# A change to a kernel

A Trainium2 kernel in Tile. Each change is traced through the code before it is run; then its result is given, and at the end why.

## The reference

~~~python
import numpy as np
import jax
import jax.numpy as jnp
def _softmax(x, axis=-1):
    return jax.nn.softmax(x, axis=axis)
def _gelu(x):
    return jax.nn.gelu(x, approximate=True)
def _silu(x):
    return jax.nn.silu(x)
def _sigmoid(x):
    return jax.nn.sigmoid(x)
def _layernorm(x, axis=-1, eps=1e-5):
    m = jnp.mean(x, axis=axis, keepdims=True)
    v = jnp.var(x, axis=axis, keepdims=True)
    return (x - m) / jnp.sqrt(v + eps)
def _scatter_add(tgt, idx, src, axis=0):
    return tgt.at[idx].add(src)
def _segment_sum(src, seg, n):
    return jax.ops.segment_sum(src, seg, n)
kernel_name = 'mk_adj_preln_d2_adj_512_dbc679'
def setup_inputs(seed: int = 0):
    np.random.seed(seed)
    _w = jnp.asarray
    def _rec_inputs():
        import jax
        import jax.numpy as jnp
        _gk = jax.random.key(seed)
        x = -0.0002928 + 1 * jax.random.normal(jax.random.fold_in(_gk, 1), (4096, 512), jnp.float32)
        _a = jax.random.bernoulli(jax.random.fold_in(_gk, 2), 0.0078125, (4096, 4096))
        _a = jnp.logical_or(_a, jnp.swapaxes(_a, -1, -2))
        _a = jnp.logical_or(_a, jnp.eye(4096, dtype=bool))
        _af = _a.astype(jnp.float32)
        _af = _af * jax.random.uniform(jax.random.fold_in(_gk, 3), (4096, 4096), jnp.float32, 0.05, 5.41998)
        adj = _af
        return x, adj
    x, adj = _rec_inputs()
    def _L0_gnn_setup():
        import jax, jax.numpy as jnp
        import numpy as np
        N = 8192
        D = 512
        key = jax.random.key(seed)
        ks = jax.random.split(key, 6)
        s = 1.0 / np.sqrt(D)
        return {'x': jax.random.normal(ks[0], (N, D), jnp.float32), 'spatial_encoding': jax.random.normal(ks[1], (N, N), jnp.float32), 'edge_encoding': jax.random.normal(ks[2], (N, N), jnp.float32), 'Wq': jax.random.normal(ks[3], (D, D), jnp.float32) * s, 'bq': jnp.zeros((D,), jnp.float32), 'Wk': jax.random.normal(ks[4], (D, D), jnp.float32) * s, 'bk': jnp.zeros((D,), jnp.float32), 'Wv': jax.random.normal(ks[5], (D, D), jnp.float32) * s, 'bv': jnp.zeros((D,), jnp.float32)}
    _L0_gnn_all = _L0_gnn_setup()
    _L0_gnn_in = {k: v for k, v in _L0_gnn_all.items() if k in ('Wq', 'bq', 'Wk', 'bk', 'Wv', 'bv', )}
    del _L0_gnn_all
    def _L1_gnn_setup():
        import jax, jax.numpy as jnp
        import numpy as np
        N, IN_DIM, OUT_DIM, NHEAD = (4096, 512, 64, 8)
        LK_ALPHA = 0.2
        EPS = 1e-06
        NEG_FILL = -32768.0
        key = jax.random.key(seed)
        kx, kw, ka1, ka2, kg = jax.random.split(key, 5)
        x = jax.random.normal(kx, (N, IN_DIM), dtype=jnp.float32)
        lim_w = 1.414 * np.sqrt(6.0 / (IN_DIM + OUT_DIM * NHEAD))
        W = jax.random.uniform(kw, (IN_DIM, OUT_DIM * NHEAD), minval=-lim_w, maxval=lim_w, dtype=jnp.float32)
        lim_a = 1.414 * np.sqrt(6.0 / (OUT_DIM + NHEAD))
        a1 = jax.random.uniform(ka1, (OUT_DIM, NHEAD), minval=-lim_a, maxval=lim_a, dtype=jnp.float32)
        a2 = jax.random.uniform(ka2, (OUT_DIM, NHEAD), minval=-lim_a, maxval=lim_a, dtype=jnp.float32)
        adj = (jax.random.uniform(kg, (N, N)) < 0.05).astype(jnp.float32)
        adj = jnp.maximum(adj, jnp.eye(N, dtype=jnp.float32))
        graph = adj
        mask = adj.astype(bool)
        a_ln = jnp.ones((OUT_DIM,), dtype=jnp.float32)
        b_ln = jnp.zeros((OUT_DIM,), dtype=jnp.float32)
        return {'x': x, 'graph': graph, 'mask': mask, 'W': W, 'a1': a1, 'a2': a2, 'a_ln': a_ln, 'b_ln': b_ln}
    _L1_gnn_all = _L1_gnn_setup()
    _L1_gnn_in = {k: v for k, v in _L1_gnn_all.items() if k in ('W', 'a1', 'a2', 'a_ln', 'b_ln', )}
    del _L1_gnn_all
    return {
        "x": x,
        "adj": adj,
        "L0_gnn_Wq": _L0_gnn_in["Wq"],
        "L0_gnn_bq": _L0_gnn_in["bq"],
        "L0_gnn_Wk": _L0_gnn_in["Wk"],
        "L0_gnn_bk": _L0_gnn_in["bk"],
        "L0_gnn_Wv": _L0_gnn_in["Wv"],
        "L0_gnn_bv": _L0_gnn_in["bv"],
        "L1_gnn_W": _L1_gnn_in["W"],
        "L1_gnn_a1": _L1_gnn_in["a1"],
        "L1_gnn_a2": _L1_gnn_in["a2"],
        "L1_gnn_a_ln": _L1_gnn_in["a_ln"],
        "L1_gnn_b_ln": _L1_gnn_in["b_ln"],
    }
def reference(x, adj, L0_gnn_Wq, L0_gnn_bq, L0_gnn_Wk, L0_gnn_bk, L0_gnn_Wv, L0_gnn_bv, L1_gnn_W, L1_gnn_a1, L1_gnn_a2, L1_gnn_a_ln, L1_gnn_b_ln):
    import jax
    import jax.numpy as jnp
    def _L0_gnn_ref(x, spatial_encoding, edge_encoding, Wq, bq, Wk, bk, Wv, bv):
        import jax, jax.numpy as jnp
        import numpy as np
        N = 8192
        D = 512
        q = x @ Wq.T + bq
        k = x @ Wk.T + bk
        v = x @ Wv.T + bv
        scale = 1.0 / jnp.sqrt(jnp.asarray(q.shape[-1], q.dtype))
        a = q @ k.T * scale + spatial_encoding + edge_encoding
        attn = jax.nn.softmax(a, axis=-1)
        return attn @ v
    def _L1_gnn_ref(x, graph, mask, W, a1, a2, a_ln, b_ln):
        import jax, jax.numpy as jnp
        import numpy as np
        N, IN_DIM, OUT_DIM, NHEAD = (4096, 512, 64, 8)
        LK_ALPHA = 0.2
        EPS = 1e-06
        NEG_FILL = -32768.0
        n = x.shape[0]
        nX = (x @ W).reshape(n, NHEAD, OUT_DIM).transpose(1, 0, 2)
        mean = nX.mean(-1, keepdims=True)
        std = jnp.std(nX, axis=-1, ddof=1, keepdims=True)
        nX = a_ln * (nX - mean) / (std + EPS) + b_ln
        at1 = jnp.einsum('kno,ok->kn', nX, a1)[:, :, None]
        at2 = jnp.einsum('kno,ok->kn', nX, a2)[:, :, None]
        kg = at1 + at2.transpose(0, 2, 1)
        kg = jax.nn.leaky_relu(kg, negative_slope=LK_ALPHA)
        kg = kg * graph[None, :, :]
        mg = jnp.where(mask[None, :, :], kg, NEG_FILL)
        attention = jax.nn.softmax(mg, axis=-1)
        y = attention @ nX + nX
        y = y.transpose(1, 0, 2).reshape(n, NHEAD * OUT_DIM)
        return jax.nn.elu(y)
    h = jnp.maximum(_layernorm(x, axis=-1), 0.0)
    x = x + _L0_gnn_ref(h, adj, adj, L0_gnn_Wq, L0_gnn_bq, L0_gnn_Wk, L0_gnn_bk, L0_gnn_Wv, L0_gnn_bv)
    h = jnp.maximum(_layernorm(x, axis=-1), 0.0)
    x = x + _L1_gnn_ref(h, adj, adj, L1_gnn_W, L1_gnn_a1, L1_gnn_a2, L1_gnn_a_ln, L1_gnn_b_ln)
    return x
~~~

## The kernel

This version passes the check below. Parts that the changes do not touch are left out, as marked.

~~~python
import math
from contextlib import ExitStack
import concourse.bass as bass
import concourse.tile as tile
from concourse import mybir
from concourse.bass import ts
from concourse.masks import make_identity
from concourse._compat import with_exitstack
F32 = mybir.dt.float32
BF16 = mybir.dt.bfloat16
AF = mybir.ActivationFunctionType
ALU = mybir.AluOpType
# ... lines 13 to 15 left out
P = 128
N = 4096
D = 512
NH = 8
HD = 64
NB = N // P
SB = 4
NS = NB // SB
# ... lines 24 to 29 left out
LOWEST = -3.0e38
GC = 512
NI = N // GC
HG = 4
# ... lines 34 to 86 left out
):
    nc = tc.nc
    seq = tc.keep_in_program_order
# ... lines 90 to 94 left out
    const = ctx.enter_context(tc.tile_pool(name="const", bufs=1))
    dram = ctx.enter_context(tc.tile_pool(name="dram", bufs=1, space=DRAM))
    ident = const.tile([P, P], F32, name="ident")
    make_identity(nc, ident)
    ident_b = const.tile([P, P], BF16, name="ident_b")
    nc.vector.tensor_copy(ident_b, ident)
    mhalf = const.tile([P, SB * NH], F32, name="mhalf")
    nc.vector.memset(mhalf, -0.5)
    at2m = const.tile([P, NB, NH], F32, name="at2m")
    HB = HD + 1
    back = const.tile([P, 2, HB], F32, name="back")
# ... lines 106 to 109 left out
    h_d = dram.tile([NS, P, KC, GC], F32, name="h_d")
    s_d = dram.tile([NS, P, 4, KC // 2, 2, P], F32, name="s_d")
    q_d = dram.tile([NI, P, KC, GC], F32, name="q_d")
    t_d = dram.tile([NI, P, 4, KC // 2, GC // 2], F32, name="t_d")
    x1_d = dram.tile([NI, 2, P, 2, SB, P], F32, name="x1_d")
    gT_d = dram.tile([NB, P, N], F32, name="gT_d")
    nT_d = dram.tile([NB, P, N], BF16, name="nT_d")
    z2_d = dram.tile([P, 2, N], BF16, name="z2_d")
    z1_d = dram.tile([P, 2, N], BF16, name="z1_d")
    nX_d = dram.tile([NB, P, D], F32, name="nX_d")
    own_d = dram.tile([NI, 2, P, 2, SB, P], F32, name="own_d")
    u4_d = dram.tile([NB, NH, P], F32, name="u4_d")
    at2_d = dram.tile([NB, P, NH], F32, name="at2_d")
    def store_block(queue, ap, ic, b, rows):
        for g in range(2):
            seq(queue.dma_start(
                out=ap[ic, g, :, :, b, :],
                in_=rows[:, ts(g, 2 * P)].rearrange("p (f d) -> p f d", d=P),
            ))
    def inverse_root(engine, pool, v, n, name):
# ... lines 130 to 134 left out
        seq(engine.tensor_scalar(w, w, -0.5, 1.5, ALU.mult, ALU.add))
        seq(engine.tensor_mul(r, r, w))
        return r
    def means(pool, rows, name):
        st = pool.tile([P, SB, 6], F32, name=f"{name}st", tag=f"{name}st", bufs=2)
        mv = pool.tile([P, SB, 2], F32, name=f"{name}mv", tag=f"{name}mv", bufs=2)
        for b in range(SB):
            seq(nc.vector.bn_stats(st[:, b, :], rows[b]))
# ... lines 143 to 146 left out
    bln2_sb = const.tile([P, HD], F32, name="bln2_sb")
    at_b = const.tile([P, 2, NH], F32, name="at_b")
    coef = const.tile([P, SB, 2, 2, 2], F32, name="coef")
    parts = const.tile([P, SB, 4, HG, 32], BF16, name="parts")
    def over_heads(t):
        return t.unsqueeze(1).to_broadcast([P, NH, HD])
    def over_dims(t):
        return t.unsqueeze(2).to_broadcast([P, NH, HD])
    def attention_vectors(prod):
        for t, a in ((aa[0], a1T), (aa[1], a2T)):
            seq(nc.scalar.dma_start(
                out=t.rearrange("p h e -> p (h e)"), in_=a[None, :].to_broadcast([P, D])
            ))
        for t, a in ((aln_sb, a_ln), (bln2_sb, b_ln)):
            seq(nc.scalar.dma_start(out=t, in_=a[None, :].to_broadcast([P, HD])))
        prod = prod.rearrange("p (h e) -> p h e", e=HD)
        for e in range(2):
            seq(nc.vector.tensor_scalar_mul(aa[e], aa[e], SLOPE))
# ... lines 165 to 171 stand in the diff
        seq(nc.vector.memset(parts[:, :, 0:2, :, 3:6], 1.0))
        seq(nc.vector.memset(parts[:, :, 2:4, :, 0:3], 1.0))
        seq(nc.vector.memset(back, 0.0))
        mine = const.tile([P, 2], F32, name="mine")
        lastm = const.tile([P, 1], F32, name="lastm")
        seq(nc.vector.tensor_scalar_mul(lastm, aln_sb[:, HF : HF + 1], -1.0))
        for e in range(2):
            block = ident[:, e * HD : e * HD + HF]
            seq(nc.vector.tensor_mul(back[:, e, 0:HF], block, aln_sb[:, 0:HF]))
            seq(nc.vector.tensor_reduce(mine[:, e : e + 1], block, AX.X, ALU.add))
            seq(nc.vector.tensor_mul(back[:, e, HF : HF + 1], mine[:, e : e + 1], lastm))
            seq(nc.vector.tensor_copy(back[:, e, HD:HB], ident[:, e * HD + HF : (e + 1) * HD]))
    prep = ctx.enter_context(tc.tile_pool(name="prep", bufs=1))
    w1_sb = prep.tile([P, KC, NH, HD], F32, name="w1_sb")
    w1a_sb = prep.tile([P, KC, 2, NH], F32, name="w1a_sb")
    def center_weights():
        m = prep.tile([P, KC, NH], F32, name="w1m")
        seq(nc.vector.tensor_reduce(m, w1_sb, AX.X, ALU.add))
        seq(nc.vector.tensor_scalar_mul(m, m, 1.0 / HD))
        seq(nc.vector.tensor_sub(w1_sb, w1_sb, m.unsqueeze(3).to_broadcast([P, KC, NH, HD])))
    def weigh_weights(k):
        for e in range(2):
            t = prep.tile([P, NH, HD], F32, name="prod", tag="prod", bufs=2)
            seq(nc.gpsimd.tensor_mul(t, w1_sb[:, k], aa[e]))
            seq(nc.vector.tensor_reduce(w1a_sb[:, k, e, :], t, AX.X, ALU.add))
    def make_ready(ic, x1s, small, at_step, gap, last):
# ... lines 198 to 201 left out
        rows = slice(ic * SB, (ic + 1) * SB)
# ... lines 203 to 216 left out
        def norm(b):
            r, shift = state["ln"]
            xn = prep.tile([P, D], F32, name="xn", tag="xn", bufs=1)
            seq(nc.scalar.activation(
                xn, x1s[b], AF.Identity, scale=r[:, b : b + 1], bias=shift[:, b : b + 1]
            ))
            state["xn"] = xn
        def turn():
# ... lines 225 to 229 left out
            seq(nc.scalar.activation(h1, m, AF.Relu))
            state["h1"] = h1
        def project():
            h1 = state.pop("h1")
            m = small([P, 2, GC] if last else [P, GC])
# ... lines 235 to 258 left out
        def variance(b):
            seq(nc.vector.tensor_reduce(var[:, b, :], state.pop("sq"), AX.X, ALU.add))
        def flat(t):
            return t.rearrange("p b h -> p (b h)")
        def root_of(b):
            v = var[:, b, :]
            seq(nc.gpsimd.tensor_scalar(v, v, 1.0 / (HD - 1.0), 1e-30, ALU.mult, ALU.max))
# ... lines 266 to 271 left out
        def root():
            v = flat(var)
            seq(nc.gpsimd.tensor_scalar(v, v, 1.0 / (HD - 1.0), 1e-30, ALU.mult, ALU.max))
# ... lines 275 to 278 left out
        def inverse():
            seq(nc.vector.reciprocal(flat(var), state.pop("r")))
        def scale(b):
# ... lines 282 to 286 left out
        def products(b):
            scale(b)
# ... lines 289 to 291 left out
        def sums_of(b):
            for e in range(2):
                seq(nc.vector.tensor_reduce(at[:, b, e, :], state.pop(e), AX.X, ALU.add))
        def own(b):
            o = prep.tile([P, NH, HD], F32, name="own", tag="prod", bufs=2)
            seq(nc.gpsimd.tensor_mul(o, features(b), over_heads(aln_sb)))
            seq(nc.gpsimd.tensor_add(o, o, over_heads(bln2_sb)))
            store_block(nc.sync, own_d, ic, b, o.rearrange("p h e -> p (h e)"))
        def split():
            seq(nc.gpsimd.tensor_add(
                at, at, at_b.unsqueeze(1).to_broadcast([P, SB, 2, NH])
# ... lines 303 to 305 left out
            nc.sync.dma_start(out=at2_d[rows].rearrange("q p h -> p q h"), in_=at2s)
            for q in range(SB):
                nc.sync.dma_start(
                    out=at2m[q * R : (q + 1) * R, rows, :],
# ... lines 310 to 312 left out
            seq(nc.gpsimd.tensor_mul(
                at2c, at[:, :, 1, :], coef.rearrange("p b g f e -> p b (g f e)")
            ))
            for e, (kind, first) in enumerate(((2, 3), (0, 0))):
                rest = prep.tile([P, SB, NH], F32, name="rest", tag="rest", bufs=2)
                left = at2c if e else at[:, :, 0, :]
                for i in range(3):
                    piece = parts[:, :, kind : kind + 2, :, first + i]
                    seq(nc.gpsimd.tensor_copy(piece, left.rearrange("p b (g h) -> p b g h", h=HG)))
                    if i < 2:
                        seq(nc.gpsimd.tensor_sub(
                            rest.rearrange("p b (g h) -> p b g h", h=HG),
                            left.rearrange("p b (g h) -> p b g h", h=HG), piece,
                        ))
                        left = rest
        def sides(b):
            r = ic * SB + b
            m = small([P, 4, P])
            for kind in range(4):
                seq(nc.tensor.matmul(
                    m[:, kind, :], parts[:, b, kind].rearrange("p h r -> p (h r)"),
                    ident_b, start=True, stop=True,
                ))
            zc = prep.tile([P, 4, P], BF16, name="zc", tag="zc", bufs=2)
            seq(nc.scalar.copy(zc, m))
            for g in range(2):
                nc.sync.dma_start(
                    out=rows_of_sources(z2_d[:, g, ts(ic, GC)])[:, b],
                    in_=zc[:, g, :].rearrange("p (c r) -> p c r", r=R),
                )
            nc.sync.dma_start(out=z1_d[:, :, ts(r, P)], in_=zc[:, 2:4, :])
        def fours():
# ... lines 345 to 349 left out
            seq(nc.scalar.copy(u4c, m))
            nc.sync.dma_start(out=u4_d[rows].rearrange("b h p -> (b h) p"), in_=u4c)
# ... lines 352 to 356 left out
        for b in range(SB):
# ... lines 358 to 364 left out
            if last:
                at_step(d + 4, root_of, b)
                at_step(d + 5, inverse_of, b, late=True)
                at_step(d + 6, scale, b)
# ... lines 369 to 388 left out
    with tc.tile_pool(name="early", bufs=2) as early, tc.tile_pool(name="kv", bufs=1) as kv:
        aa.extend(kv.tile([P, NH, HD], F32, name=f"a{e}_sb") for e in (1, 2))
        v = kv.tile([P, NB, D], F32, name="v")
        TILES = [(ic, jt) for ic in range(NI) for jt in range(NB)]
# ... lines 393 to 403 left out
        def load_adj0(s):
            ic, jt = TILES[s]
# ... lines 406 to 439 left out
        def load_hidden(sb):
            for t, ap in zip(hidden_tiles(sb), (h_d, s_d)):
                flat = "p a b -> p (a b)" if ap is h_d else "p a b c d -> p (a b c d)"
                seq(nc.sync.dma_start(out=t.rearrange(flat), in_=ap[sb].rearrange(flat)))
        with tc.tile_pool(name="proj_c", bufs=1) as pc, tc.tile_pool(
            name="proj", bufs=2
        ) as work, tc.tile_pool(name="proj_ps", bufs=2, space=PSUM) as psum:
# ... lines 447 to 469 left out
            def hidden(sb, xt):
                h, sums = hidden_tiles(sb)
                for k in range(KC):
                    pt = psum.tile([P, 512], F32, name="pt", tag="pt", bufs=2)
# ... lines 474 to 486 left out
                for t, ap in ((h, h_d), (sums, s_d)):
                    flat = "p a b -> p (a b)" if ap is h_d else "p a b c d -> p (a b c d)"
# ... lines 489 to 516 left out
                    prep.tile([P, KC // 2, H], F32, name="ts", tag="x1", bufs=SB) for _ in range(4)
# ... lines 518 to 556 left out
            for k in range(KC):
# ... lines 558 to 563 left out
                seq(nc.scalar.copy(a_sb[:, k, :], pa_ps))
            seq(nc.vector.tensor_reduce(c_sb, wk_rows, AX.X, ALU.add))
# ... lines 566 to 592 left out
        with tc.tile_pool(name="attn", bufs=2) as work, tc.tile_pool(
            name="attn_ps", bufs=2, space=PSUM
        ) as psum:
            ones = work.tile([P, 1], F32, name="ones", tag="ones", bufs=1)
            nc.vector.memset(ones, 1.0)
            later = {}
# ... lines 599 to 601 left out
            def load_residual(ic):
                rows_of[ic] = []
                for b in range(SB):
                    x1 = prep.tile([P, D], F32, name="x1", tag="x1", bufs=SB)
                    nc.sync.dma_start(out=x1, in_=x[ts(ic * SB + b, P), :])
                    rows_of[ic].append(x1)
            def swap(s):
                turned[s] = work.tile([P, GC], F32, name="aT", tag="aT", bufs=6)
                turn_blocks(turned[s], raws.pop(s), TILES[s][1] % SB)
            def for_layer_1(s):
                ic, jt = TILES[s]
                aT = turned[s]
                ng = work.tile([P, GC], BF16, name="ng", tag="ng", bufs=2)
                seq(nc.vector.tensor_scalar(ng, aT, 0.0, NEG_BIG, ALU.is_equal, ALU.mult))
                gs = work.tile([P, GC], F32, name="gs", tag="gs", bufs=2)
                seq(nc.vector.scalar_tensor_tensor(gs, ng, G_MASKED / NEG_BIG, aT, ALU.mult, ALU.add))
                nc.sync.dma_start(out=nT_d[jt, :, ts(ic, GC)], in_=ng)
                nc.sync.dma_start(out=gT_d[jt, :, ts(ic, GC)], in_=gs)
            def product(out, s, name_a, name_b, start):
                ic, jt = TILES[s]
                sides = zip(side_a(jt // SB, jt % SB // 2, name_a), side_b(ic, name_b))
                for k, (a, b) in enumerate(sides):
                    seq(nc.tensor.matmul(
                        out, a, b, start=start and k == 0, stop=k == 1,
                        skip_group_check=not start,
                    ))
            def add_part(s, half, part):
                p = turned[s][:, ts(half, H)]
                seq(nc.vector.tensor_add(p, p, part))
            def exponent0(s):
                ic, jt = TILES[s]
                p = turned.pop(s)
                seq(nc.scalar.activation(p, p, AF.Exp, scale=2.0))
                if jt == 0:
                    totals[ic] = work.tile([P, GC], F32, name="total", tag="total", bufs=2)
# ... lines 637 to 640 left out
            def weighted(s, b):
                ic, jt = TILES[s]
                if jt == 0 and b == 0:
                    sums[ic] = [
                        psum.tile([P, D], F32, name=f"acc{b}", tag=f"acc{b}", bufs=1)
                        for b in range(SB)
                    ]
                seq(nc.tensor.matmul(
                    sums[ic][b], probs[s][:, ts(b, P)], v[:, jt, :], start=jt == 0, stop=jt == NB - 1
# ... lines 650 to 673 left out
            def chunk_end(s, ic):
# ... lines 675 to 684 left out
                def divide(b):
                    seq(nc.vector.scalar_tensor_tensor(
                        x1s[b], accs[b], rinv[:, b : b + 1], x1s[b], ALU.mult, ALU.add
# ... lines 688 to 691 left out
            def rows_done(s, ic, pt4, x1s):
                seq(nc.vector.tensor_tensor(low0, low0, pt4, ALU.min))
                seq(nc.vector.tensor_tensor(high0, high0, pt4, ALU.max))
                if ic + 1 < NI:
                    store_rows(ic, x1s)
                    def at_step(d, f, *a, late=False):
                        later.setdefault(s + 1 + d, []).append(lambda: f(*a))
# ... lines 699 to 712 left out
            for s in range(0, n_tiles, 2):
                ic, jt = TILES[s]
# ... lines 715 to 719 left out
                if jt == 16 and ic + 1 < NI:
# ... lines 721 to 736 left out
                for f in later.pop(s, []):
# ... lines 738 to 750 left out
                for f in later.pop(s + 1, []):
                    f()
                if jt + 2 == NB:
                    rest = chunk_end(s + 1, ic)
                if jt == 28 and ic:
                    load_residual(ic)
            rest()
    nX = []
    with tc.tile_pool(name="ga_in", bufs=2) as inputs, tc.tile_pool(
        name="ga_g", bufs=2
    ) as adjs, tc.tile_pool(name="gat", bufs=1) as gat, tc.tile_pool(
        name="ga", bufs=2
    ) as work, tc.tile_pool(name="ga_ps", bufs=2, space=PSUM) as psum:
        JB = 4
        STEPS = [(ic, hg, jt) for ic in range(NI) for hg in range(NH // HG) for jt in range(NB)]
        n_steps = len(STEPS)
# ... lines 767 to 772 stand in the diff
            seq(nc.sync.dma_start(
                out=z2, in_=z2_d[:, STEPS[q * JB][1], jt * P : (jt + JB) * P]
            ))
            ng = inputs.tile([P, JB, GC], BF16, name="nb", tag="nb", bufs=2)
            seq(nc.sync.dma_start(
                out=ng, in_=nT_d[jt : jt + JB, :, ts(ic, GC)].rearrange("t p i -> p t i")
            ))
            nx = inputs.tile([P, JB, GC], BF16, name="nx", tag="nx", bufs=2)
            for r in range(2):
                seq(nc.sync.dma_start(
                    out=nx[ts(r, HD)],
                    in_=nT_d[jt : jt + JB, ts(1 - r, HD), ts(ic, GC)].rearrange("t p i -> p t i"),
                ))
            g = adjs.tile([P, JB, GC], F32, name="g", tag="g", bufs=2)
            seq(nc.sync.dma_start(
                out=g, in_=gT_d[jt : jt + JB, :, ts(ic, GC)].rearrange("t p i -> p t i")
            ))
            loads[q] = (g, (ng, nx), z2)
        def cols(ic, hg):
            rows = slice(ic * GC, (ic + 1) * GC)
# ... lines 793 to 808 stand in the diff
                ap[r, c.start + f * P : c.start + (f + 1) * P].rearrange("(b p) d -> p b d", p=P)
# ... lines 810 to 841 stand in the diff
            rights[n] = right
        def both_heads(n):
            return loads[n // JB][0][:, STEPS[n][2] % JB, :].unsqueeze(1).to_broadcast([P, 2, GC])
        def right_leaky(n):
            ic, hg, jt = STEPS[n]
            t = work.tile([P, HG, GC], F32, name="t", tag="t", bufs=6)
# ... lines 848 to 854 stand in the diff
        def right_weigh(n):
            t = logits[n]
            seq(nc.gpsimd.tensor_mul(t[:, 2:4, :], t[:, 2:4, :], both_heads(n)))
        def left_weigh(n):
            seq(nc.vector.tensor_mul(logits[n][:, 0:2, :], lefts.pop(n), both_heads(n)))
        def exponent(n, heads=slice(0, HG)):
            t = logits[n][:, heads, :]
            seq(nc.scalar.activation(t, t, AF.Exp))
        def values(n, hf):
            ic, hg, jt = STEPS[n]
            grp = groups[ic, hg]
            if jt == 0 and hf == 0:
                grp["acc"] = [
                    psum.tile([P, GC], F32, name=f"acc{hf}", tag=f"acc{hf}", bufs=1) for hf in range(2)
                ]
            t = logits.pop(n) if hf else logits[n]
# ... lines 871 to 877 stand in the diff
            ob = work.tile([P, 2, GC], F32, name="ob", tag="ob", bufs=1)
            y = work.tile([P, 2, SB * 2, HD], F32, name="y", tag="y", bufs=1)
# ... lines 880 to 887 stand in the diff
                else:
# ... lines 889 to 898 stand in the diff
                rinv = inverses[:, ic, hg, hf, ks[0] : ks[-1] + 1]
                seq(nc.vector.reciprocal(rinv, v[:, :, :, HD]))
                seq(nc.vector.tensor_mul(
                    y[:, hf].rearrange("p (k q) e -> p k q e", k=2)[:, ks[0] : ks[-1] + 1],
                    v[:, :, :, 0:HD],
                    rinv.unsqueeze(3).to_broadcast([P, len(ks), 4, HD]),
                ))
            def add(t, what):
                seq(nc.gpsimd.dma_start(out=flat(t), in_=what, accum_op=ALU.add))
            def of_group(ap):
# ... lines 909 to 929 stand in the diff
                    nc.sync.dma_start(
                        out=ap, in_=e[:, f].rearrange("p (b h) e -> p b (h e)", h=2)
                    )
            if n > n_steps:
                of_rows = [last_in[0][:, 2 * k : 2 * k + 2, :] for k in range(2)]
                def half(t, hf):
                    return t[:, hf].rearrange("p q e -> p (q e)")
                copies()
                to_rows(0)
                divide(0)
                to_rows(1)
                divide(1)
                room()
# ... lines 943 to 955 stand in the diff
                        in_=e[:, hf].rearrange("p (b h) e -> p b (h e)", h=2),
                    )
# ... lines 958 to 976 stand in the diff
            for q in range(SB):
                seq(nc.sync.dma_start(
                    out=nX[k][q * R : (q + 1) * R].rearrange("p c h e -> p c (h e)"),
                    in_=nX_d[k * SB + q].rearrange("(c r) d -> r c d", r=R),
                ))
        def ones_in(k):
            seq(nc.vector.memset(nX[k][:, :, :, HF:HD], 1.0))
        load_features(0)
        left, left_late = {}, {}
        def at_step(d, f, *a, late=False):
            (left_late if late else left).setdefault(1 + d, []).append(lambda: f(*a))
# ... lines 988 to 993 left out
        def extra(n, place):
            for f in later.pop((n, place), []):
                f()
        last_in = []
        for n in range(n_steps + 4):
            q = n // JB + 1
            if n == n_steps:
                last_in.append(work.tile([P, HG, GC], F32, name="t", tag="t", bufs=6))
                for k, ap in enumerate((own_d, x1_d)):
                    seq(nc.sync.dma_start(
                        out=last_in[0][:, 2 * k : 2 * k + 2, :].rearrange("p f c -> p (f c)"),
                        in_=ap[NI - 1, 1].rearrange("p f b d -> p (f b d)"),
                    ))
            if n == 1:
                store_rows(NI - 1, last_rows)
            if n % JB == (2 if q == NS - 1 else 0) and q < n_steps // JB:
                load_adj(q)
                if q < NS:
# ... lines 1012 to 1017 stand in the diff
                f()
            if n + 1 < n_steps:
                left_sums(n + 1)
            if n % JB == 2 and n // JB < NS:
                ones_in(n // JB)
# ... lines 1023 to 1035 stand in the diff
                    loads.pop((n - 4) // JB)
            if done and STEPS[n - 4][2] == NB - 1:
                if ready:
                    exponent(n - 2, slice(0, 2))
                finish(n, *STEPS[n - 4][:2])
                if ready:
                    exponent(n - 2, slice(2, 4))
            elif ready:
                exponent(n - 2)
            for f in left_late.pop(n, []):
                f()
# ... lines 1047 to 1085 left out
):
    nc = tc.nc
    const = ctx.enter_context(tc.tile_pool(name="const", bufs=1))
    dram = ctx.enter_context(tc.tile_pool(name="dram", bufs=1, space=DRAM))
    ident = const.tile([P, P], F32, name="ident")
    make_identity(nc, ident)
    q_d = dram.tile([NB, P, KC, P], F32, name="q_d")
    x1_d = dram.tile([N, D], F32, name="x1_d")
    def relu_layernorm_T(src, sb, work, psum):
# ... lines 1095 to 1106 left out
        for c in range(SB):
            nc.vector.tensor_scalar(
                xt[:, c, :], xt[:, c, :], mv[:, c, 0:1], rstd[:, c : c + 1], ALU.subtract, ALU.mult
            )
        hT = work.tile([P, KC, SB * P], F32, name="hT", tag="hT", bufs=2)
        for k in range(KC):
            pt = psum.tile([P, 512], F32, name="pt", tag="pt", bufs=2)
            for c in range(SB):
                nc.tensor.transpose(pt[:, ts(c, P)], xt[:, c, ts(k, P)], ident)
            nc.scalar.activation(hT[:, k, :], pt, AF.Relu)
        return hT
    with tc.tile_pool(name="kv", bufs=1) as kv:
        kT = kv.tile([P, KC, N], F32, name="kT")
        v = kv.tile([P, NB, D], F32, name="v")
        with tc.tile_pool(name="proj_c", bufs=1) as pc, tc.tile_pool(
            name="proj", bufs=2
        ) as work, tc.tile_pool(name="proj_ps", bufs=2, space=PSUM) as psum:
# ... lines 1124 to 1132 left out
            nc.scalar.dma_start(out=bv_sb, in_=bv[None, :].to_broadcast([P, D]))
            half_scale = 0.5 / math.sqrt(D)
            for sb in range(NS):
                hT = relu_layernorm_T(x, sb, work, psum)
                qs = work.tile([P, KC, SB * P], F32, name="qs", tag="qs", bufs=2)
                for o in range(KC):
# ... lines 1139 to 1143 left out
                    nc.vector.tensor_scalar(
                        qs[:, o, :], pq, bq_sb[:, o : o + 1], half_scale, ALU.add, ALU.mult
# ... lines 1146 to 1148 left out
                for o in range(KC):
# ... lines 1150 to 1154 left out
                    nc.scalar.activation(
                        kT[:, o, ts(sb, 512)], pk, AF.Identity, bias=bk_sb[:, o : o + 1]
# ... lines 1157 to 1164 left out
        with tc.tile_pool(name="attn", bufs=2) as work, tc.tile_pool(
            name="attn_ps", bufs=2, space=PSUM
        ) as psum:
# ... lines 1168 to 1175 left out
            def scores(s, qt):
                m8 = work.tile([P, NC], F32, name="m8", tag="m8", bufs=2)
                for c in range(NC):
# ... lines 1179 to 1183 left out
                    nc.vector.tensor_tensor_reduce(
                        out=s[:, ts(c, 512)], in0=ps, in1=s[:, ts(c, 512)], scale=2.0, scalar=LOWEST,
                        op0=ALU.add, op1=ALU.max, accum_out=m8[:, c : c + 1],
# ... lines 1187 to 1190 left out
            def weighted_values(i, s, xi, total):
                rinv = work.tile([P, 1], F32, name="rinv", tag="rinv", bufs=2)
                nc.vector.reciprocal(rinv, total)
                acc = psum.tile([P, D], F32, name="acc", tag="acc", bufs=2)
                def av(g, pT):
                    for t in range(4):
                        j = 4 * g + t
                        nc.tensor.matmul(
                            acc, pT[:, ts(t, P)], v[:, j, :], start=j == 0, stop=j == NB - 1
                        )
                last = None
                for g in range(NC):
                    pt = psum.tile([P, 512], F32, name="pt", tag="pt", bufs=3)
                    for t in range(4):
                        nc.tensor.transpose(pt[:, ts(t, P)], s[:, ts(4 * g + t, P)], ident)
                    pT = work.tile([P, 512], F32, name="pT", tag="pT", bufs=3)
                    if g % 2:
                        nc.scalar.copy(pT, pt)
                    else:
                        nc.vector.tensor_copy(pT, pt)
# ... lines 1211 to 1215 left out
                nc.vector.scalar_tensor_tensor(o, acc, rinv, xi, ALU.mult, ALU.add)
                nc.sync.dma_start(out=x1_d[ts(i, P), :], in_=o)
            tiles = {0: load(0), 1: load(1)}
            negm = scores(*tiles[0][:2])
            for i in range(NB):
                s, _, xi = tiles.pop(i)
                total = work.tile([P, 1], F32, name="total", tag="total", bufs=2)
                nc.scalar.activation(s, s, AF.Exp, bias=negm, accum_out=total)
                if i + 1 < NB:
                    negm = scores(*tiles[i + 1][:2])
                if i + 2 < NB:
                    tiles[i + 2] = load(i + 2)
                weighted_values(i, s, xi, total)
    gat = ctx.enter_context(tc.tile_pool(name="gat", bufs=1))
    nX = gat.tile([P, NB, D], F32, name="nX")
    at1 = gat.tile([P, NB, NH], F32, name="at1")
    at1s = gat.tile([P, NB, NH], F32, name="at1s")
    rows = gat.tile([3 * NH, N], BF16, name="rows")
    sel = gat.tile([3 * NH, NH, P], BF16, name="sel")
    with tc.tile_pool(name="gat_c", bufs=1) as pc, tc.tile_pool(name="gat_w", bufs=2) as work, tc.tile_pool(
        name="gat_ps", bufs=2, space=PSUM
    ) as psum:
# ... lines 1238 to 1243 left out
        for t, a in ((a1_sb, a1T), (a2_sb, a2T), (aln_sb, a_ln), (bln_sb, b_ln)):
            nc.scalar.dma_start(out=t, in_=a[None, :].to_broadcast(list(t.shape)))
        ident_b = pc.tile([P, P], BF16, name="ident_b")
# ... lines 1247 to 1297 left out
    with tc.tile_pool(name="ga", bufs=2) as work, tc.tile_pool(name="ga_ps", bufs=2, space=PSUM) as psum:
        ITEMS = [(i, h) for i in range(NB) for h in range(NH)]
# ... lines 1300 to 1322 left out
        def weigh(n):
            i, _ = ITEMS[n]
# ... lines 1325 to 1350 left out
        for n, (i, h) in enumerate(ITEMS):
            if h == 0:
                blocks[i]["y"] = work.tile([P, D], F32, name="y", tag="y", bufs=2)
                blocks[i]["acc"] = psum.tile([P, D], F32, name="acc1", tag="acc1", bufs=2)
# ... lines 1355 to 1363 left out
            acc = blocks[i]["acc"][:, ts(h, HD)]
# ... lines 1365 to 1371 left out
            for g in range(NC):
                pt = psum.tile([P, 512], F32, name="pt1", tag="pt1", bufs=2)
# ... lines 1374 to 1390 left out
_SHAPE = (N, D)
def kernel(**inputs):
# ... lines 1393 to 1413 left out
    for name, v in laid.items():
        v = np.ascontiguousarray(v)
        arrays[f"in_{name}_dram"] = v
        args.append(
            nc.dram_tensor(f"in_{name}_dram", v.shape, mybir.dt.from_np(v.dtype), kind="ExternalInput").ap()
        )
    args.append(nc.dram_tensor("out_dram", _SHAPE, F32, kind="ExternalOutput").ap())
# ... lines 1421 to 1424 left out
~~~

## The check

Each version is built for the chip and then run in the instruction-level simulator with its race detector on. The run must end, and the outputs must be finite and agree with the reference within bounds. A version can fail by a data race, a semaphore race, a deadlock, NaN or inf, wrong values, a read of memory that it has not written, or a refusal by the build. The simulator fills memory that was never written with NaN and refuses most reads of bytes that still belong to an earlier tile. Tile gives a tile its slot at its first write; tiles of one tag take their slots in the order in which the code first writes them, while other ready work may be reordered; a deadlock over slots is found when the kernel is built.

## Change 1, to the kernel above

~~~diff
--- before.py
+++ after.py
@@ -165,7 +165,7 @@
             seq(nc.vector.tensor_mul(prod, aa[e], over_heads(bln2_sb)))
             seq(nc.vector.tensor_reduce(at_b[:, e, :], prod, AX.X, ALU.add))
             seq(nc.vector.tensor_mul(aa[e], aa[e], over_heads(aln_sb)))
-        seq(nc.vector.tensor_scalar_mul(bln2_sb, bln2_sb, 2.0))
+        seq(nc.vector.tensor_scalar(bln2_sb, bln2_sb, 2.0, -1.0, ALU.mult, ALU.add))
         seq(nc.vector.memset(coef[:, :, :, 0, :], 1.0))
         seq(nc.vector.memset(coef[:, :, :, 1, :], 5.0))
         seq(nc.vector.memset(parts, 0.0))
@@ -767,6 +767,9 @@
         inverses = gat.tile([P, NI, 2, 2, 2, 4], F32, name="inverses")
         loads, logits, groups = {}, {}, {}
         later = {}
+        z1_lefts = [gat.tile([P, GC], BF16, name=f"z1_left{k}") for k in range(2)]
+        for z in z1_lefts:
+            seq(nc.vector.memset(z, 0.0))
         def load_adj(q):
             ic, _, jt = STEPS[q * JB]
             z2 = inputs.tile([P, JB * P], BF16, name="z2", tag="z2", bufs=2)
@@ -793,16 +796,22 @@
             return rows, slice(hg * HG * HD, (hg + 1) * HG * HD)
         def open_group(n, queue):
             ic, hg, _ = STEPS[n]
+            z1_left = z1_lefts[(2 * ic + hg) % 2]
+            for first in (0, HD):
+                rows = slice(first, first + 6)
+                seq(queue.dma_start(out=z1_left[rows, :], in_=z1_d[rows, hg, ts(ic, GC)]))
             z1 = inputs.tile([P, GC], BF16, name="z1", tag="z1", bufs=2)
             seq(queue.dma_start(out=z1, in_=z1_d[:, hg, ts(ic, GC)]))
             u4 = inputs.tile([P, 2, GC], F32, name="u4", tag="u4", bufs=2)
-            for e in range(2):
-                seq(queue.dma_start(
-                    out=u4[:, e, :].rearrange("p (b i) -> p b i", i=P),
-                    in_=u4_d[ic * SB : (ic + 1) * SB, hg * HG + 2 + e, :]
-                    .unsqueeze(0).to_broadcast([P, SB, P]),
-                ))
-            groups[ic, hg] = {"z1": z1, "u4": u4}
+            groups[ic, hg] = {"z1": z1, "z1_left": z1_left, "u4": u4}
+            load_u4(n, 0, queue)
+        def load_u4(n, e, queue):
+            ic, hg, _ = STEPS[n]
+            seq(queue.dma_start(
+                out=groups[ic, hg]["u4"][:, e, :].rearrange("p (b i) -> p b i", i=P),
+                in_=u4_d[ic * SB : (ic + 1) * SB, hg * HG + 1 + 2 * e, :]
+                .unsqueeze(0).to_broadcast([P, SB, P]),
+            ))
         def pair_rows(ap, ic, hg):
             r, c = cols(ic, hg)
             return [
@@ -810,32 +819,36 @@
                 for f in range(2)
             ]
         lefts, rights = {}, {}
-        def z_product(n, hh, out, start, stop=False):
+        def z_product(n, hh, out, start):
             ic, hg, jt = STEPS[n]
             rows = slice(32 * hh, 32 * hh + 6)
             seq(nc.tensor.matmul(
                 out, loads[n // JB][2][rows, ts(jt % JB, P)], groups[ic, hg]["z1"][rows, :],
-                start=start, stop=stop, skip_group_check=not start,
+                start=bool(start), stop=False, skip_group_check=not start,
             ))
         def left_sums(n):
             lefts[n] = psum.tile([P, 2, GC], F32, name="l", tag="l", bufs=2)
-            for hh in range(2):
-                z_product(n, hh, lefts[n][:, hh, :], True, True)
+            ic, hg, jt = STEPS[n]
+            for r, c in ((0, 0), (1, 1), (0, 1), (1, 0)):
+                seq(nc.tensor.matmul(
+                    lefts[n][ts(c, HD), r, :], loads[n // JB][2][ts(r, HD), jt % JB * P + c * HD :][:, :HD],
+                    groups[ic, hg]["z1_left"][ts(r, HD), :], start=True, stop=True,
+                ))
         def left_relu(n):
             seq(nc.scalar.activation(lefts[n], lefts[n], AF.Relu, scale=4.0))
         def sums(n):
             jt = STEPS[n][2]
             left = lefts[n]
             right = [psum.tile([P, GC], F32, name=f"r{e}", tag=f"r{e}", bufs=1) for e in range(2)]
-            out = [left[:, 0, :], left[:, 1, :], right[0], right[1]]
-            for hh in (2, 3, 0, 1):
-                z_product(n, hh, out[hh], hh > 1)
+            out = [left[:, 0, :], right[0], left[:, 1, :], right[1]]
+            for hh in (1, 3, 0, 2):
+                z_product(n, hh, out[hh], hh % 2)
             masks = loads[n // JB][1]
-            for first in (2, 0):
+            for first in (1, 0):
                 for r, c in ((0, 0), (1, 1), (0, 1), (1, 0)):
                     rows = ts(r, HD)
                     seq(nc.tensor.matmul(
-                        out[first + r][ts(c, HD), :], ident_b[rows, rows],
+                        out[first + 2 * r][ts(c, HD), :], ident_b[rows, rows],
                         masks[r != c][rows, jt % JB, :], start=False, stop=True,
                         skip_group_check=first == 0,
                     ))
@@ -848,7 +861,7 @@
             logits[n] = t
             right, u4 = rights.pop(n), groups[ic, hg]["u4"]
             for e in (1, 0):
-                h = hg * HG + 2 + e
+                h = hg * HG + 1 + 2 * e
                 seq(nc.vector.scalar_tensor_tensor(
                     t[:, 2 + e, :], u4[:, e, :], at2m[:, jt, h : h + 1], right[e], ALU.max, ALU.add
                 ))
@@ -871,7 +884,7 @@
             for e in range(2):
                 seq(nc.tensor.matmul(
                     grp["acc"][hf][ts(e, HD), :], nX[jt // SB][:, jt % SB, hg * HG + 2 * hf + e, :],
-                    t[:, 2 * hf + e, :], start=jt == 0, stop=jt == NB - 1,
+                    t[:, hf + 2 * e, :], start=jt == 0, stop=jt == NB - 1,
                 ))
         def finish(n, ic, hg):
             grp = groups.pop((ic, hg))
@@ -880,8 +893,8 @@
             def room():
                 grp["e"] = work.tile([P, 2, SB * 2, HD], F32, name="e", tag="ob", bufs=1)
             def copies():
-                for hf in range(2):
-                    seq(nc.scalar.copy(ob[:, hf, :], grp["acc"][hf]))
+                seq(nc.scalar.copy(ob[:, 0, :], grp["acc"][0]))
+                seq(nc.vector.tensor_copy(ob[:, 1, :], grp["acc"][1]))
             def to_rows(hf, ks=range(2)):
                 if len(ks) == 2:
                     pt = psum.tile([P, 2, GC], F32, name="pt1", tag="l", bufs=2)
@@ -889,10 +902,12 @@
                     pt = psum.tile([P, 1, GC], F32, name="pt1", tag="r1", bufs=1)
                 for b in range(2 * ks[0], 2 * ks[-1] + 2):
                     col = (b % 2) * 2 * HB
-                    seq(nc.tensor.matmul(
-                        pt[:, b // 2 - ks[0], col : col + 2 * HB], ob[:, hf, ts(b, P)],
-                        back.rearrange("p e c -> p (e c)"), start=True, stop=True,
-                    ))
+                    for c in range(2):
+                        seq(nc.tensor.matmul(
+                            pt[ts(c, HD), b // 2 - ks[0], col : col + 2 * HB],
+                            ob[:, hf, b * P + c * HD : b * P + (c + 1) * HD],
+                            back.rearrange("p e c -> p (e c)"), start=True, stop=True,
+                        ))
                 grp["pt"] = pt[:, :, 0 : 4 * HB].rearrange("p k (q c) -> p k q c", c=HB)
             def divide(hf, ks=range(2)):
                 v = grp.pop("pt")
@@ -909,21 +924,12 @@
                 return ap[ic, hg].rearrange("p f b d -> p (f b d)")
             def flat(t):
                 return t.rearrange("p f q e -> p (f q e)")
-            def minus(hf):
-                seq(nc.scalar.activation(grp["e"][:, hf], y[:, hf], AF.Relu, scale=-1.0))
-            def exps(hf):
-                e = grp["e"][:, hf]
-                seq(nc.scalar.activation(e, e, AF.Exp, scale=-1.0))
             def negative():
-                seq(nc.gpsimd.tensor_scalar(flat(grp["e"]), flat(y), 0.0, LOWEST, ALU.min, ALU.max))
+                seq(nc.gpsimd.tensor_scalar(flat(grp["e"]), flat(y), -1.0, LOWEST, ALU.min, ALU.max))
             def positive():
-                seq(nc.gpsimd.tensor_scalar(flat(y), flat(y), -LOWEST, 0.0, ALU.min, ALU.max))
-            def exp_of(hf):
-                e = grp["e"][:, hf]
-                seq(nc.scalar.activation(e, e, AF.Exp))
-            def join(hf):
-                e, z = (t[:, hf].rearrange("p q e -> p (q e)") for t in (grp["e"], y))
-                seq(nc.vector.scalar_tensor_tensor(e, e, -1.0, z, ALU.add, ALU.add))
+                seq(nc.gpsimd.tensor_scalar(flat(y), flat(y), -LOWEST, -1.0, ALU.min, ALU.max))
+            def exp_of(e):
+                seq(nc.scalar.activation(e, e, AF.Exp, bias=1.0))
             def close():
                 e = grp["e"]
                 for f, ap in enumerate(pair_rows(out, ic, hg)):
@@ -943,13 +949,11 @@
                 e = grp["e"]
                 for hf in range(2):
                     seq(nc.vector.tensor_add(half(y, hf), half(y, hf), of_rows[0][:, hf]))
-                    minus(hf)
-                    exps(hf)
-                    seq(nc.vector.tensor_scalar_max(half(y, hf), half(y, hf), 0.0))
+                    seq(nc.vector.tensor_scalar_min(half(e, hf), half(y, hf), -1.0))
+                    exp_of(half(e, hf))
+                    seq(nc.vector.tensor_scalar_max(half(y, hf), half(y, hf), -1.0))
                 for hf, queue in enumerate((nc.sync, nc.scalar)):
-                    seq(nc.vector.scalar_tensor_tensor(
-                        half(e, hf), half(e, hf), -1.0, half(y, hf), ALU.add, ALU.add
-                    ))
+                    seq(nc.vector.tensor_add(half(e, hf), half(e, hf), half(y, hf)))
                     seq(nc.vector.tensor_add(half(e, hf), half(e, hf), of_rows[1][:, hf]))
                     queue.dma_start(
                         out=pair_rows(out, ic, hg)[hf],
@@ -958,19 +962,18 @@
                 return
             for hf in range(2):
                 for k in range(2):
-                    d = 1 + 2 * hf + k
-                    later.setdefault((n + d, "mid"), []).append(
+                    later.setdefault((n + 1 + 2 * hf + k, "mid"), []).append(
                         lambda hf=hf, k=k: (to_rows(hf, range(k, k + 1)), divide(hf, range(k, k + 1)))
                     )
             for d, f in (
                 (5, lambda: add(y, of_group(own_d))), (8, room), (8, negative), (9, positive),
-                (10, lambda: exp_of(0)), (12, lambda: exp_of(1)),
-                (11, lambda: join(0)), (13, lambda: join(1)),
-                (14, lambda: add(grp["e"], of_group(x1_d))), (17, close),
+                (10, lambda: exp_of(flat(grp["e"]))), (12, lambda: add(grp["e"], flat(y))),
+                (15, lambda: add(grp["e"], of_group(x1_d))), (21, close),
             ):
                 later.setdefault((n + d, "end"), []).append(f)
             copies()
         open_group(0, nc.sync)
+        load_u4(0, 1, nc.sync)
         load_adj(0)
         def load_features(k):
             nX.append(gat.tile([P, SB, NH, HD], F32, name=f"nX{k}"))
@@ -1012,6 +1015,8 @@
                     load_features(q)
             if n + 10 < n_steps and STEPS[n + 10][2] == 0:
                 open_group(n + 10, nc.sync)
+            if n + 6 < n_steps and STEPS[n + 6][2] == 0:
+                load_u4(n + 6, 1, nc.sync)
             if n < n_steps:
                 sums(n)
             for f in left.pop(n, []):
@@ -1023,13 +1028,14 @@
             if n < n_steps:
                 right_leaky(n)
                 right_weigh(n)
-                left_weigh(n)
             if n + 1 < n_steps:
                 left_relu(n + 1)
             done, ready = 0 <= n - 4 < n_steps, 0 <= n - 2 < n_steps
             if done:
                 values(n - 4, 0)
             extra(n, "mid")
+            if n < n_steps:
+                left_weigh(n)
             if done:
                 values(n - 4, 1)
                 if n % JB == 3:
~~~

### Trace

1. The hunks in order.
 - `bln2_sb` becomes 2b−1. The neighbouring `coef` memsets are unchanged.
 - Two `z1_left` constants (BF16, 1 KiB per partition each) are zeroed.
 - `open_group` fills rows 0–5 and 64–69 of one of them; the `u4` loading is split and its heads become 1+2e.
 - `left_sums` becomes four 64x64 matmuls. `sums` renumbers heads: 0 and 2 go to the left PSUM tile, 1 and 3 to `r0`, `r1`.
 - `right_leaky` and `values` follow with `1 + 2 * e` and `hf + 2 * e`.
 - `copies` splits over ScalarE and VectorE. `to_rows` splits into 64-partition halves.
 - ELU is rewritten around −1 with `bias=1.0`; the join becomes an accumulating DMA.
 - `load_u4(n + 6, 1)` is added and `left_weigh` moves later.

2. ELU first. `own` adds the new `bln2_sb`, so y' = y−1. `negative` gives min(y', −1), and `exp_of` with bias 1 gives exp(min(y,0)). `positive` gives max(y', −1) = max(y,0)−1. The sum is ELU. `at_b` is formed from `bln2_sb` above the altered line, so it still sees plain b. An immediate bias is legal, as the Trainium skill's ScalarE page says scale and bias may be immediates. The last chunk follows the same identity through `tensor_scalar_min`, `exp_of`, `tensor_scalar_max` and `tensor_add`. The algebra holds.

3. `z1_left`: is anything unwritten read? The memset covers all 128 partitions, then rows 0–5 and 64–69 are loaded. Row block r=0 of `z2` also holds head 1's rows 32–37, but these meet zeros. Rows 64–69 are head 2 and rows 96–101 meet zeros. `parts` is zeroed before its pieces are set, so the other `z2` rows are finite. The buffer index (2ic+hg)%2 alternates per group of 32 steps. Group 1 is opened at n=22; group 2 reuses buffer 0 at n=54, after group 0's last left product at n=30. Tile orders that overwrite.

4. PSUM in `left_sums`: do different row tiles share a bank? Output `lefts[n][ts(c, HD), r, :]` puts r in bank r (512 fp32 = 2 KiB). (0,0) and (0,1) use row tile 0 and bank 0; (1,1) and (1,0) use row tile 64 and bank 1. Each row tile keeps its own bank, and the two c halves are different quadrants, so each `start=True` clears only its own half's bits. After the Relu the bits remain set and heads 0, 2 accumulate with start 0%2 and 2%2, both False. Heads 1, 3 start with True. Mask matmuls with `first + 2 * r` reach out[1], out[3], then out[0], out[2], again one row tile per bank.

5. Head bookkeeping. t slots: 0 = head 0, 1 = head 2 (left), 2 = head 1, 3 = head 3 (right). `values` wants head 2hf+e at slot hf+2e: head 0→0, 1→2, 2→1, 3→3. `u4` and `at2m` use 1+2e. These agree.

6. `u4` timing: group 1's entry is made at n=22, its second half is loaded at n=26 (n+6=32), and the first read is in `right_leaky(32)`. Group 0 has its explicit call. Both halves are written before reading.

7. What feeds the two paths? The vectors are scaled by `SLOPE` (0.2), so with s = a1+a2 the left path computes Relu(4s)+s, which is leaky(5s) when at2's coefficient is 1. The right path computes max(u4, at2m) + right. For leaky this needs right = a1+5a2 with max(4a1, −4a2). The coefficient is applied in `split`: `at[:, :, 1, :]` times `coef.rearrange("p b g f e -> p b (g f e)")`, where head = 4g+2f+e. The printed memsets are `coef[:, :, :, 0, :]` = 1.0 and `coef[:, :, :, 1, :]` = 5.0. So heads 0,1 of a group get 1 and heads 2,3 get 5. That matched the former left pair (0,1) and right pair (2,3).

8. Does anything re-key `coef` to e? The context lines in the diff show both memsets kept with the f index. `parts` is filled in natural head order by `"p b (g h) -> p b g h"`, and `z_product` reads rows 32*hh. No printed line moves the factor. So head 1 (right) now carries a1+a2 in place of a1+5a2, and head 2 (left) carries a1+5a2 where a1+a2 is wanted. The at2 term varies with the source node over which the softmax sums, so it does not cancel.

9. How large is head 2's error? Its pre-weight value is Relu(4(a1+5a2)) + (a1+5a2), which for a positive sum is at1+5·at2 in unscaled terms. With a2 uniform in ±0.408 over 64 standardized features, at2 has a spread near 1.9, so this value has a spread near 9.6. It is multiplied by adjacency weights up to 5.42, and `exponent` applies plain Exp with no maximum subtracted. Fp32 Exp overflows above about 88.7: at weight 5 a value of 17.7 suffices, under two spreads. Each row has about 64 neighbours, so over 4096 rows many entries overflow. The correct logits reach only about 12·5.4 = 65, so the earlier kernel stayed finite.

10. Consequence: `exponent` writes inf into t slot 1; `values` multiplies inf by features of both signs and by the ones column, giving inf or NaN in `acc[1]`. `to_rows` then multiplies inf by zeros of `back`, giving NaN; the reciprocal and product do not repair it. The clamps in `negative` and `positive` come later. What becomes of `inverses` and whether the second, slower kernel is chosen from it stands in omitted lines.

11. Remaining places. `to_rows` uses K=128 and M=64 with outputs at partitions 0 and 64; 130 columns per product fit the bank. `e` takes the `ob` slot at n+8, after the last `to_rows` at n+4, and `close` at n+21 precedes the next group's `finish`. `left_weigh(n)` still precedes `exponent(n)` two steps later and `left_sums(n+2)`, which reuses its slot. The accumulating DMAs are on gpsimd, as the skill's DMA page requires; Tile orders them by their shared bytes.

12. Weighing: scheduling, slots and banks close. The unmoved `coef` is certain on every schedule: heads 1 and 2 of each group get wrong logits, and head 2's overflow Exp, so non-finite values should show before a comparison. If the clamps hid them, the values would be wrong instead. The forecast is inf or NaN.

Verdict before the run: it produces NaN or inf (chance of passing: 5 in 100).

### Result

The version produced NaN or inf.

~~~text
NonfiniteError: dt.float32@t_10408_set:[[2048, 128], [1, 2048]]_acted has 7 nonfinite elements, 0.0026702880859375%
~~~

## Trying a fix

Steps 7 to 10 found it. The named [128, 2048] matches `t`'s `HG` by `GC`, which `exponent` passes through Exp; 7 of 262144 elements are nonfinite. The 1.0 and 5.0 memsets of `coef` must follow e, as heads now do; no other printed place keys by f.

~~~diff
--- before.py
+++ after.py
@@ -167,6 +167,6 @@
             seq(nc.vector.tensor_mul(aa[e], aa[e], over_heads(aln_sb)))
         seq(nc.vector.tensor_scalar(bln2_sb, bln2_sb, 2.0, -1.0, ALU.mult, ALU.add))
-        seq(nc.vector.memset(coef[:, :, :, 0, :], 1.0))
-        seq(nc.vector.memset(coef[:, :, :, 1, :], 5.0))
+        seq(nc.vector.memset(coef[:, :, :, :, 0], 1.0))
+        seq(nc.vector.memset(coef[:, :, :, :, 1], 5.0))
         seq(nc.vector.memset(parts, 0.0))
         seq(nc.vector.memset(parts[:, :, 0:2, :, 3:6], 1.0))
~~~

With head = 4g+2f+e, heads 0 and 2 now get 1.0 and heads 1 and 3 get 5.0, as the left and right paths need. The two memsets still cover all of `coef`, with a step of two elements, and add no tile or instruction. A wrong value or a race later in the run, hidden by the early stop, is the remaining risk; the traced slots, banks and ELU algebra make it small. Chance of passing: 88 in 100.

The patched version passed the check.

The pass bears out `coef` as the fault, and the two memsets went in as one patch, so neither was tested alone. It cures the fault: the factors now follow e. It adds no order and gives up no part of the change. "No other printed place keys by f" is too wide: `pair_rows` and `store_block` still use f, for column halves of the output, and need no mending. The patched version was not run on a chip.

## Why change 1 failed

The rule comes from the code: the factor on at2 must be 1 for a head on the Relu path and 5 for a head on the max path, so the axis that picks the path must also pick the factor. Before the change f picked both, and that agreement protected the memsets. A chip would compute the same wrong logits; whether left-out code falls back to the second kernel is unseen (not run).

The trace in hindsight. Steps 7 to 9 decided it: the unmoved `coef` axis, then the size of head 2's logit. Step 10 follows inf to NaN downstream, but the message reports an activation result of `t`'s size, so the run stopped likely at `exponent`. Step 9's "about 12·5.4 = 65" is an estimate. Step 7's right-path formula rests on the unprinted lines that scale `u4` and `at2m`, and step 10 leaves the choice of the second kernel open. The patched version, differing only in two memsets, settles for the simulator the doubts of steps 2 to 6 and 11: the ELU, `z1_left`, the banks and the slots.

To carry over. When a change re-pairs heads between two compute paths, check that each per-head constant table, such as `coef` indexed by f and e, is re-keyed along the same axis as the paths that consume it.
